# A change to a kernel

A Trainium2 kernel in raw Bass. Each change is traced through the code before it is run; then its result is given, and at the end why.

## The inputs

From the reference program:

~~~python
kernel_name = 'mk_recurrent_d2_jaxref_r8_2ba5a2'
~~~

The reference program's inputs, by name, type and shape:

~~~text
L0_attn_x: float32 [2, 1024, 128]
L0_attn_Wq: float32 [128, 128]
L0_attn_bq: float32 [128]
L0_attn_Wk: float32 [128, 128]
L0_attn_bk: float32 [128]
L0_attn_Wv: float32 [128, 128]
L0_attn_bv: float32 [128]
L0_attn_Wp: float32 [128, 128]
L0_attn_bp: float32 [128]
L0_attn_bias_table: float32 [249, 16]
L0_attn_temperature: float32 [1]
L0_ffn_router_w: float32 [8, 128]
L0_ffn_expert_bias: float32 [8]
L0_ffn_w1: float32 [8, 256, 128]
L0_ffn_w3: float32 [8, 256, 128]
L0_ffn_w2: float32 [8, 128, 256]
L0_ffn_sw1: float32 [2, 256, 128]
L0_ffn_sw3: float32 [2, 256, 128]
L0_ffn_sw2: float32 [2, 128, 256]
L1_attn_W_Q: float32 [128, 128]
L1_attn_W_K: float32 [128, 128]
L1_attn_W_V: float32 [128, 128]
L1_attn_W_O: float32 [128, 128]
L1_ffn_ln1_w: float32 [128]
L1_ffn_ln1_b: float32 [128]
L1_ffn_ln2_w: float32 [128]
L1_ffn_ln2_b: float32 [128]
L1_ffn_smha_sim: float32 [128, 8]
L1_ffn_smha_gates: float32 [8]
L1_ffn_q_proj: float32 [8, 128, 128]
L1_ffn_k_proj: float32 [8, 128, 128]
L1_ffn_v_proj: float32 [8, 128, 128]
L1_ffn_o_proj: float32 [8, 128, 128]
L1_ffn_moe_sim: float32 [128, 8]
L1_ffn_moe_gates: float32 [8]
L1_ffn_w1: float32 [8, 128, 128]
L1_ffn_w2: float32 [8, 128, 128]
~~~

## The kernel

This version passes the check below. Parts that the changes do not touch are left out, as marked.

~~~python
import math
from contextlib import ExitStack
import concourse.bass as bass
from concourse import mybir
F32 = mybir.dt.float32
BF16 = mybir.dt.bfloat16
F32R = mybir.dt.float32r
ALU = mybir.AluOpType
ACT = mybir.ActivationFunctionType
AX = mybir.AxisListType
P = 128
C = 128
BATCH, SEQ = 2, 1024
TOK = BATCH * SEQ
NT = TOK // P
NC = TOK // 512
HEADS, HD = 16, 8
HG = 4
NG = HEADS // HG
GROUPS = BATCH * NG
KT = SEQ // P
PARTS = 3
PAIRS = HG // 2
HALVES = 2 * GROUPS
ROWS = 6 * HD
# ... lines 26 to 28 left out
RINGS, LEAD_RING = (3, 4), 2
# ... lines 30 to 34 left out
LEAD_FROM, LEAD_REST = 10, 8
# ... lines 36 to 68 left out
def lead_parts(first):
    parts, n = [[] for _ in range(LEAD_FROM)] + [[]], 0
    for what in first:
        if what[0] in ("S", "M") and n == 2:
            parts.append([])
            n = 0
        n += what[0] == "S"
        parts[-1].append(what)
    return parts
# ... lines 78 to 80 left out
TAIL = [(HALVES - 2, i) for i in range(4)] + [(HALVES - 1, i) for i in range(8)]
AHEAD = 16
def stands_before(layer, H, stream, ends):
    if layer == 0:
        upto = min(LEAD_SCORES + SCORES_A_HALF * H, KT * HG * 2 * HALVES // 2)
        return [n for n, what in enumerate(stream) if what[0] == "S"][upto - 1] + 1
    return [n for n, what in enumerate(stream) if what[0] == "S"][ends[0] + 14 - 1] + 1
def s_stream(layer):
    stream, late, ends = [], [], []
    for H in range(HALVES):
        for n, what in enumerate(s_units(layer, H)):
# ... lines 92 to 96 left out
        if layer == 1 and H == 0:
            stream += [("K", H), ("M", H)]
            continue
        late += [("K", H, COMBINE_AFTER), ("M", H, MAX_AFTER[layer])]
# ... lines 101 to 103 left out
def second_of_pair(what):
    return what[0] == "S" and what[2] % 2 == 1
def two_halves(layer, H):
    return layer == 0 or H % 2 == 1
def cost(what):
    return what[5] + 60 if what[0] == "S" else 200
def even_steps(stream, first):
    at, plan = first, []
    for H in range(HALVES):
        here = []
        for i in range(len(t_steps(1, H))):
            count = HG if H else (8, 8, 8, 10)[i]
            n, step = 0, []
            while at < len(stream) and (n < count or stream[at][0] != "S"):
# ... lines 118 to 127 left out
def partners(step):
    count = sum(what[0] == "S" for what in step)
    wider = (count - HG) // 2
    slots, n = [[] for _ in range(HG)], 0
    room = [1 + 2 * (wider // HG + (j < wider % HG)) if count else 0 for j in range(HG)]
    j = 0
    for what in step:
# ... lines 135 to 138 left out
def s_plan(layer):
    stream, ends = s_stream(layer)
    if layer == 1:
        first = stands_before(1, 0, stream, ends)
        return stream[:first], even_steps(stream, first)
    marks = [min(stands_before(layer, H, stream, ends), len(stream)) if H + 1 < HALVES else len(stream) for H in range(HALVES)]
    plan = []
    for H in range(HALVES):
        part = stream[marks[H]:marks[H + 1] if H + 1 < HALVES else len(stream)]
        steps = t_steps(layer, H)
# ... lines 149 to 155 stand in the diff
            done += cost(what)
        plan.append(here)
    return stream[:marks[0]], plan
def ring_of(layer):
    first, plan = s_plan(layer)
    place, n = {}, 0
    for what in first + [w for H in plan for step in H for w in step]:
# ... lines 163 to 166 left out
def ring_banks(layer, first, count):
    lead = sum(what[0] != "K" for what in first) if layer == 0 else 0
    banks = [U % (LEAD_RING if U < lead else RINGS[layer]) for U in range(count)]
    before = [max((V for V in range(U) if banks[V] == banks[U]), default=None) for U in range(count)]
    return banks, before
# ... lines 172 to 179 left out
CHAIN_0 = {"hs": 14, "stats": 15, "sqrt": 15, "norm": 16, "z": 17, "split": 19, "rows": 18, "logits": 19, "gate": 20, "comb": 21}
CHAIN_1 = {"hs": 22, "stats": 23, "sqrt": 23, "norm": 23, "z": 26, "split": 29, "rows": 28, "logits": 30, "gate": 31, "comb": 33}
# ... lines 182 to 198 left out
def block_net(nc, a, out):
    ctx = ExitStack()
    with ctx:
# ... lines 202 to 207 left out
        q_dram = [dram(f"q_dram{l}", (GROUPS * HG, ROWS, SEQ), BF16) for l in range(2)]
        k_dram = [dram(f"k_dram{l}", (GROUPS * HG, TROWS, SEQ), BF16) for l in range(2)]
        sum_dram = [dram(f"sum_dram{l}", (HALVES, HG, 512), F32) for l in range(2)]
        drev_dram = dram("drev_dram", (NG, HG, 2, PARTS, DREV), BF16)
        comb_dram = [dram(f"comb_dram{n}", (P, P), F32) for n in range(3)]
        PS = ctx.enter_context(nc.psum_tensor("PS", [P, 8 * 512], F32))
        def bank(n, lo=0, hi=512):
            return PS[:, n * 512 + lo:n * 512 + hi]
        xT = sb("xT", [P, TOK])
        xnT = sb("xnT", [P, TOK])
# ... lines 218 to 229 left out
        wq = sb("wq", [P, 2, C])
        wk = sb("wk", [P, 2, C])
# ... lines 232 to 283 left out
        ztok = at(40, 8).rearrange("p (t c) -> p t c", t=NT)
# ... lines 285 to 289 left out
        q32b, k32b = [at(16, 4), at(24, 4)], [at(20, 4), at(28, 4)]
        sum_rows = combT
        qspb = [bf(k, 6).rearrange("p (a t) -> p a t", a=PARTS) for k in (100, 112)]
        kspb = [bf(k, 6).rearrange("p (a t) -> p a t", a=PARTS) for k in (106, 118)]
        late_pairs = ((q32b[1], qspb[1]), (k32b[1], kspb[1]))
        first_stats = at(24, 1)[:, 0:6 * KT].rearrange("p (t n) -> p t n", t=KT)
# ... lines 296 to 353 left out
        z_ready = sem("z_ready")
        ss_ready, norm_ready = sem("ss_ready"), sem("norm_ready")
        tr_ps, tr_ev = sem("tr_ps"), sem("tr_ev")
        q_ps, k_ps, v_ps = sem("q_ps"), sem("k_ps"), sem("v_ps")
        q_ev, k_ev, v_ev = sem("q_ev"), sem("k_ev"), sem("v_ev")
        hi_done, rest_done, mid_done, split_done = sem("hi_done"), sem("rest_done"), sem("mid_done"), sem("split_done")
# ... lines 360 to 373 left out
        att = [{n: sem(f"{n}{l}") for n in (
            "ld0", "ld1", "ld2", "ld3", "m_ld",
            "ring_full", "ring_free", "st_ps", "e_done", "av_done", "o_ev", "mx_ready", "mp_ready", "v_staged",
            "sum_in", "sum_inv", "sum_out", "rb_in", "r_done", "pj_ps", "pj_ev")}
            for l in range(2)]
# ... lines 379 to 391 left out
        for l in range(2):
# ... lines 393 to 398 left out
            banks, before = ring_banks(l, first_part, count)
# ... lines 400 to 415 left out
        def steps_before(l, H):
            return sum(len(t_steps(l, K)) for K in range(H))
# ... lines 418 to 423 left out
        def turn_bank(what, lo=0, hi=512):
# ... lines 425 to 455 left out
        def store_qk(eng, l, b):
            if l == 1 and b == 1:
                eng.wait_ge(rest_done, 9)
            else:
                eng.wait_ge(split_done, 4 * l + 2 * b + 1)
# ... lines 461 to 466 left out
            if l == 1 and b == 1:
                eng.wait_ge(rest_done, 10)
            else:
                eng.wait_ge(split_done, 4 * l + 2 * b + 2)
# ... lines 471 to 478 left out
        def _(sp):
# ... lines 480 to 482 left out
            first = [(dst[:, 0, :], a[name]) for dst, name in ((wq, "L0_attn_Wq"), (wk, "L0_attn_Wk"), (wv, "L0_attn_Wv"))]
# ... lines 484 to 517 left out
            def max_rows(l, H):
# ... lines 519 to 522 left out
                for j in range(HG):
                    row, first = 64 * (j % 2) + ROWS, 12 * (PAIRS * (j % 2) + j // 2)
                    dst = Qs[l][G][row:row + PARTS, j // 2, 512 * h:512 * (h + 1)].rearrange("p (q t) -> p q t", t=P)
                    sp.dma_start(dst, mrow[first:first + 12, H % 2, :]).then_inc(A["m_ld"], 16)
# ... lines 527 to 616 left out
            sp.wait_ge(split_done, 4)
# ... lines 618 to 639 left out
            def rw_behind(H, *experts):
                sp.wait_ge(att[1]["st_ps"], HG * steps_before(1, H + 1))
# ... lines 642 to 645 left out
            sp.wait_ge(att[1]["st_ps"], HG * steps_before(1, HALVES))
# ... lines 647 to 650 left out
            sp.wait_ge(att[1]["r_done"], HALVES)
# ... lines 652 to 668 left out
        def _(pool):
# ... lines 670 to 699 left out
            def attention(l):
                A = att[l]
                pool.wait_ge(v_ev, 4 if l == 0 else 6)
                def stage(G):
                    if G >= 2:
                        pool.wait_ge(A["av_done"], steps_before(l, 2 * (G - 1)))
                    src = V[:, G, :, :].rearrange("p k (j c) -> p k j c", j=HG)
                    g.tensor_copy(Vst[:, G % 2, :, :, 0:HD], src).then_inc(A["v_staged"], 1)
                def max_parts(H):
# ... lines 709 to 721 left out
                    g.tensor_tensor(part[2], rest, part[1], ALU.subtract).then_inc(A["mp_ready"], 1)
                def normalise(H):
                    G, h = H // 2, H % 2
                    pool.wait_ge(A["rb_in"], 16 * (H + 1))
                    g.tensor_tensor(OT[:, G, 512 * h:512 * (h + 1)], Osb[:, h, :], RB[l][:, h, :], ALU.mult).then_inc(A["r_done"], 1)
# ... lines 727 to 747 left out
                for n, (src, dst) in enumerate(late_pairs):
                    pool.wait_ge(hi_done, 4 + 2 + n + 1)
                    g.tensor_tensor(src, src, dst[:, 0, :], ALU.subtract).then_inc(rest_done, 1)
                max_parts(0)
                for n, (src, dst) in enumerate(late_pairs):
                    pool.wait_ge(mid_done, 4 + 2 + n + 1)
                    g.tensor_tensor(dst[:, 2, :], src, dst[:, 1, :], ALU.subtract).then_inc(rest_done, 1)
# ... lines 755 to 767 left out
            def weights_split(n, half):
# ... lines 769 to 774 left out
                for k in (0, 256):
                    own.link(g.tensor_copy(hi[:, k:k + 256], w[:, k:k + 256]))
                    g.tensor_tensor(lo[:, k:k + 256], w[:, k:k + 256], hi[:, k:k + 256], ALU.subtract).then_inc(ew_split, 1)
# ... lines 778 to 781 left out
            own.link(g.memset(Vst[:, :, :, :, HD:HD + 1], 1.0))
            def weights_lo(q):
                pool.wait_ge(whi_made, q + 1)
                g.tensor_tensor(w_r[:, q % 2, 1, :], w13[:, q % 2, :], w_r[:, q % 2, 0, :], ALU.subtract).then_inc(wlo_made, 1)
            def gate_unit(k):
# ... lines 787 to 789 left out
                if routed(k):
# ... lines 791 to 793 left out
                    g.tensor_tensor(fu[:, k % 4, :], fu[:, k % 4, :], cwb[:, (e - 1) % 2, chunk(part_of(k))], ALU.mult).then_inc(g_made, 1)
            weights_lo(0)
            for c in range(NC):
                part = slice(512 * c, 512 * (c + 1))
                pool.wait_ge(xhi_made, c + 1)
                g.tensor_tensor(x_r[1][:, part], xnT[:, part], x_r[0][:, part], ALU.subtract).then_inc(xlo_made, 1)
            def rest_of_sums():
                pool.wait_ge(comb_stored, 16)
                own.link(g.memset(combT[:, :], 0.0))
                g.affine_select(out=combT[:, :], in_=combT[:, :], compare_op=ALU.not_equal, fill=1.0, base=-HD,
                                pattern=[[-32, HG], [0, 32]], channel_multiplier=1).then_inc(const_done, 1)
            attention(0)
            attention(1)
            pool.wait_ge(mw_hi, 1)
            w = fw[:, 4 * 1024:5 * 1024].rearrange("p (e c) -> p e c", e=EXP)
            g.tensor_tensor(w_e_lo[4], w, w_e_hi[4], ALU.subtract).then_inc(mw_split, 1)
            for c in range(NC):
                pool.wait_ge(n2hi_made, c + 1)
                g.tensor_tensor(n2_r[1][:, chunk(c)], xnT[:, chunk(c)], n2_r[0][:, chunk(c)], ALU.subtract).then_inc(n2lo_made, 1)
        @block.scalar
        def _(act):
            s = nc.scalar
            def copies(first, dst, count_from):
                for c in range(NC):
                    act.wait_ge(tr_ps, count_from + c + 1)
                    s.activation(dst(c), bank(first + c), ACT.Copy).then_inc(tr_ev, 1)
            def split_hi(l, b):
                part = slice(b * SEQ, (b + 1) * SEQ)
                pairs = ((q32b[b], qspb[b]), (k32b[b], kspb[b])) if l else (
                    (q32[:, part], qsp[:, :, part]), (k32[:, part], ksp[:, :, part]))
                for n, (src, dst) in enumerate(pairs):
                    act.wait_ge(q_ev if n == 0 else k_ev, 4 * l + 2 * b + 2)
                    s.activation(dst[:, 0, :], src, ACT.Copy).then_inc(hi_done, 1)
                for n, (src, dst) in enumerate(pairs):
                    act.wait_ge(rest_done, 4 * l + 2 * b + n + 1)
                    s.activation(dst[:, 1, :], src, ACT.Copy).then_inc(mid_done, 1)
            def rows_out(n, b_rows):
                act.wait_ge(rows_ps, n + 1)
                s.activation(lrow[n], bank(b_rows), ACT.Copy).then_inc(rows_ev, 1)
# ... lines 833 to 836 left out
            def attention(l, loads):
                A = att[l]
                def evac(H):
                    act.wait_ge(A["av_done"], steps_before(l, H + 1))
                    if H >= 2:
                        act.wait_ge(A["r_done"], H - 1)
                    s.activation(Osb[:, H % 2, :], bank(7), ACT.Copy).then_inc(A["o_ev"], 1)
                m = 0
                if -1 in loads:
                    loads[-1]()
                if l == 0:
                    for k in range(2, UNITS):
                        gate_half(k)
                    act.wait_ge(y_done, UNITS)
                    for c in range(NC):
                        s.activation(n1T[:, chunk(c)], bank(4 + c), ACT.Silu).then_inc(y_ev, 1)
                for H in range(HALVES):
                    if H in loads:
# ... lines 855 to 861 stand in the diff
                        for j in range(HG):
                            act.wait_ge(A["st_ps"], m + 1)
                            w = 512 - off
                            s.activation(Pr[:, m % 8, 0:w], st_bank(l, m, 0, w), ACT.Exp).then_inc(A["e_done"], 1)
                            m += 1
                        if H >= 1 and i == 0:
                            evac(H - 1)
                        if l == 1 and H == GATE_HALF + 2 and i == 1:
                            gate_exps(2)
                        if l == 1 and (H, i) in TAIL[:EXP]:
                            upper_part(TAIL.index((H, i)))
                evac(HALVES - 1)
            def upper_part(x):
                act.wait_ge(x_made, x + 1)
                wait_unit_used(act, x)
                s.activation(unit_x(x)[0], Xe[x % 2], ACT.Copy).then_inc(ehi_made, 1)
# ... lines 878 to 887 left out
            def weights_hi(q):
# ... lines 889 to 891 left out
                s.activation(w_r[:, q % 2, 0, :], w13[:, q % 2, :], ACT.Copy).then_inc(whi_made, 1)
# ... lines 893 to 902 left out
            copies(0, lambda c: xnT[:, 512 * c:512 * (c + 1)], 4)
            act.wait_ge(w_in, 16 * FIRST_LOADS)
            for b in range(BATCH):
                for c in (2 * b, 2 * b + 1):
                    act.wait_ge(k_ps, c + 1)
                    s.activation(k32[:, 512 * c:512 * (c + 1)], bank(c), ACT.Identity, bias=bk).then_inc(k_ev, 1)
# ... lines 909 to 911 left out
            for c in range(NC):
                part = slice(512 * c, 512 * (c + 1))
                s.activation(x_r[0][:, part], xnT[:, part], ACT.Copy).then_inc(xhi_made, 1)
# ... lines 915 to 927 left out
            attention(0, {
                2: second_batch, 3: lambda: next_group(0, 4, (2, 3)),
                4: lambda: next_group(0, 5, (0, 1)), 5: lambda: next_group(0, 5, (2, 3)),
                6: lambda: next_group(0, 6, (0, 1)), 7: lambda: next_group(0, 6, (2, 3)),
                8: lambda: next_group(0, 7, (0, 1)), 9: lambda: next_group(0, 7, (2, 3))})
            for b in range(BATCH):
# ... lines 934 to 942 stand in the diff
                s.activation(n1T[:, 512 * c:512 * (c + 1)], bank(4 + c), ACT.Identity, bias=ln_b[0], scale=ln_w[0]).then_inc(tr_ev, 1)
            act.wait_ge(tr_ev, 20)
            s.activation(zz.rearrange("p t c -> p (t c)"), n1T[:, :], ACT.Square).then_inc(sq_ready, 1)
            rows_out(1, 4)
            root_squares(1)
            def first_batch():
                act.wait_ge(qk_stored[1][0], 16 * 12)
                next_group(1, 2)
            def later_batch():
                act.wait_ge(z_ready, 12)
# ... lines 953 to 956 left out
            def last_rows():
                act.wait_ge(comb_stored, 32)
                act.wait_ge(att[1]["st_ps"], HG * steps_before(1, HALVES - 2))
# ... lines 960 to 965 left out
            attention(1, {
                -1: first_batch, 1: lambda: next_group(1, 3), 2: later_batch,
# ... lines 968 to 970 left out
                HALVES - 2: last_rows})
            def projected(c):
                act.wait_ge(att[1]["pj_ps"], c + 1)
                if c == 0:
                    act.wait_ge(att[1]["v_staged"], GROUPS)
                s.activation(sT1[:, 512 * c:512 * (c + 1)], bank((3, 7)[c % 2]), ACT.Copy).then_inc(att[1]["pj_ev"], 1)
            def second_qv(n):
                b, c, first = n // 2, n % 2, 4 * (n % 2)
                act.wait_ge(x_used, EXP * (n + 1))
                s.activation(qT[b][:, chunk(c)], bank(first), ACT.Copy, scale=1.0 / math.sqrt(C)).then_inc(x_ev, 1)
                s.activation(vT[b][:, chunk(c)], bank(first + 2), ACT.Copy).then_inc(x_ev, 1)
            for x in range(EXP, NC * EXP):
                upper_part(x)
                if x in (EXP, EXP + 1):
                    projected(x - EXP)
                if x == EXP + 1:
                    second_qv(0)
                if x == 2 * EXP + 1:
                    projected(2)
                    projected(3)
# ... lines 991 to 993 left out
            def chain(b, plan, n):
                if n == plan["hs"]:
                    for c in (2 * b, 2 * b + 1):
                        wait_turn(act, ("hs", c))
                        dst = xtok2[b][:, 4 * (c % 2):4 * (c % 2) + 4, :].rearrange("p t c -> p (t c)")
                        s.activation(dst, turn_bank(("hs", c)), ACT.Copy).then_inc(read_sem(("hs", c)), 1)
                    if b == 0:
                        act.wait_ge(fw_in, 16 * 6)
                        w = fw[:, 4 * 1024:5 * 1024].rearrange("p (e c) -> p e c", e=EXP)
                        s.activation(w_e_hi[4], w, ACT.Copy).then_inc(mw_hi, 1)
                if n == plan["sqrt"]:
# ... lines 1005 to 1007 left out
                if n == plan["z"]:
                    for c in (2 * b, 2 * b + 1):
                        wait_turn(act, ("z", c))
                        s.activation(xnT[:, chunk(c)], turn_bank(("z", c)), ACT.Identity, bias=ln_b[1], scale=ln_w[1])\
# ... lines 1012 to 1014 left out
                    s.activation(zz2[b], xnT[:, b * SEQ:(b + 1) * SEQ], ACT.Square).then_inc(sq_ready, 1)
                if n == plan["split"]:
                    act.wait_ge(o1_ps, 4)
                    for c in (2 * b, 2 * b + 1):
                        s.activation(n2_r[0][:, chunk(c)], xnT[:, chunk(c)], ACT.Copy).then_inc(n2hi_made, 1)
                if n == plan["rows"]:
                    wait_turn(act, ("rows", b))
                    s.activation(lrow2[b], turn_bank(("rows", b)), ACT.Copy).then_inc(read_sem(("rows", b)), 1)
# ... lines 1023 to 1027 left out
            for i in range(STEPS):
                if (i - VALUES_AT - 1) % 4 == 0 and 0 <= (i - VALUES_AT - 1) // 4 < NC:
                    n = (i - VALUES_AT - 1) // 4
                    act.wait_ge(o1_ps, n + 1)
                    s.activation(attnT[:, chunk(n)], bank(6), ACT.Copy).then_inc(o1_ev, 1)
# ... lines 1033 to 1040 left out
                if 2 <= i < TILES + 2:
# ... lines 1042 to 1045 left out
                    for part in range(1 + half):
# ... lines 1047 to 1049 left out
                        s.activation(PT[half][:, k0:k1, (qt % 4) * P:(qt % 4 + 1) * P],
                                     turn_bank(what, 0, (k1 - k0) * P).rearrange("p (k q) -> p k q", q=P), ACT.Copy).then_inc(read_sem(what), 1)
                chain(0, CHAIN_0, i)
                chain(1, CHAIN_1, i)
            for b in range(BATCH):
                for u in range(2 * EXP):
                    U = 16 * b + u
# ... lines 1057 to 1067 left out
            for c in range(NC):
                act.wait_ge(fin_ps, c + 1)
                s.activation(otok[:, 4 * c:4 * c + 4, :].rearrange("p t c -> p (t c)"), bank(c), ACT.Copy).then_inc(fin_ev, 1)
        @block.vector
        def _(dve):
# ... lines 1073 to 1075 left out
            def layer_norm(n, src, dst, ready=None):
# ... lines 1077 to 1090 left out
                for t in range(NT):
                    ins = v.tensor_scalar(dst[:, t, :], src[:, t, :], mean[:, t:t + 1], rs[:, t:t + 1], ALU.subtract, ALU.mult)
                    if t % 4 == 3:
                        ins.then_inc(z_ready, 1)
# ... lines 1095 to 1107 left out
            def scaled(b, n, src, dst):
# ... lines 1109 to 1111 left out
                for t in range(KT * b, KT * (b + 1)):
                    ins = v.tensor_scalar(dst[:, t, :], src[:, t, :], small[:, 0, t:t + 1], small[:, 2, t:t + 1], ALU.subtract, ALU.mult)
                    if t % 4 == 3:
                        ins.then_inc(z_ready, 1)
            def batch_norm(b, st):
                for c in (2 * b, 2 * b + 1):
                    dve.wait_ge(tr_ps, 8 + 4 * b + c % 2 + 1)
                    v.tensor_copy(xtok[:, 4 * c:4 * c + 4, :].rearrange("p t c -> p (t c)"), bank(row_bank(c))).then_inc(tr_ev, 1)
                dve.wait_ge(tr_ev, 8 + 4 * b + 2)
                moments(b, st, xtok)
                scaled(b, 2 + 2 * b, xtok, ztok)
                dve.wait_ge(z_ready, 4 * b + 6)
                moments(b, st, ztok)
            def normal_again(b):
                scaled(b, 3 + 2 * b, ztok, zz)
            def split_rest(l, b):
                part = slice(b * SEQ, (b + 1) * SEQ)
                pairs = ((q32b[b], qspb[b]), (k32b[b], kspb[b])) if l else (
                    (q32[:, part], qsp[:, :, part]), (k32[:, part], ksp[:, :, part]))
                for n, (src, dst) in enumerate(pairs):
                    dve.wait_ge(hi_done, 4 * l + 2 * b + n + 1)
                    v.tensor_tensor(src, src, dst[:, 0, :], ALU.subtract).then_inc(rest_done, 1)
                for n, (src, dst) in enumerate(pairs):
                    dve.wait_ge(mid_done, 4 * l + 2 * b + n + 1)
                    v.tensor_tensor(dst[:, 2, :], src, dst[:, 1, :], ALU.subtract).then_inc(split_done, 1)
# ... lines 1137 to 1160 left out
            def gate_shift(n):
# ... lines 1162 to 1172 left out
                v.tensor_tensor(gated[:, :, :], src[:, :, :], per_token(small[:, 7, tokens(n)], n), ALU.subtract).then_inc(gx_ready, 1)
            def gate_weights(n):
# ... lines 1175 to 1181 left out
                v.tensor_tensor(comb[:, :, :].rearrange("p e t -> p t e"), gated[:, :, :], per_token(small[:, 9, tokens(n)], n),
                                ALU.mult).then_inc(comb_ready, 1)
# ... lines 1184 to 1199 left out
            def gate_logits(n):
# ... lines 1201 to 1205 left out
                own.link(v.tensor_tensor(lg[:, :, :], raw, per_token(gl[:, n, 128:144], n), ALU.mult))
                own.link(v.tensor_tensor(lg[:, :, :], lg[:, :, :], per_expert(gl[:, n, 144:152], n), ALU.mult))
                own.link(v.tensor_tensor(lg[:, :, :], lg[:, :, :], per_expert(erow[:, n, :], n), ALU.subtract))
# ... lines 1209 to 1216 left out
            def second_logits(b):
# ... lines 1218 to 1223 left out
                own.link(v.tensor_tensor(lg[:, :, :], raw, per_token(part[:, 64:72], n), ALU.mult))
                own.link(v.tensor_tensor(lg[:, :, :], lg[:, :, :], per_expert(part[:, 72:80], n), ALU.mult))
                own.link(v.tensor_tensor(lg[:, :, :], lg[:, :, :], per_expert(erow[:, 2, :], n), ALU.subtract))
# ... lines 1227 to 1230 left out
            def second_stats(b):
# ... lines 1232 to 1240 left out
                own.link(v.tensor_scalar(m_, d_, 0.5, None, ALU.mult))
                own.link(v.tensor_tensor(d_, st[:, :, 1], st[:, :, 4], ALU.subtract))
                own.link(v.scalar_tensor_tensor(d_, d_, 0.25, d_, ALU.mult, ALU.mult))
                own.link(v.tensor_tensor(v_, st[:, :, 2], st[:, :, 5], ALU.add))
                own.link(v.scalar_tensor_tensor(v_, v_, 1.0 / C, d_, ALU.mult, ALU.add))
                v.tensor_scalar(v_, v_, LN_EPS, None, ALU.add).then_inc(var_ready, 1)
            def second_norm(b):
# ... lines 1248 to 1250 left out
                for t in range(KT):
                    n = KT * b + t
                    ins = v.tensor_scalar(ztok2[b][:, t, :], xtok2[b][:, t, :], small[:, 0, n:n + 1], small[:, 2, n:n + 1], ALU.subtract, ALU.mult)
                    if t % 4 == 3:
                        ins.then_inc(z_ready, 1)
# ... lines 1256 to 1270 left out
            def unit(x, end):
                if x < end:
                    if x == 0:
                        dve.wait_ge(att[1]["av_done"], steps_before(1, HALVES - 2))
                    if x >= 2:
                        dve.wait_ge(elo_made, x - 1)
                    unit_rows(dve, x)
                    tok = chunk(x // EXP)
                    v.tensor_tensor(Xe[x % 2], n1T[:, tok], rwb[x % EXP][:, tok], ALU.mult).then_inc(x_made, 1)
                if x >= 1 and x != EXP or x == end:
# ... lines 1281 to 1287 stand in the diff
                        if what[0] == "K":
                            H = what[1]
                            par = H % 2
                            if two_halves(l, H):
                                dve.wait_ge(A["ring_free"], last_s(l, H))
                                v.tensor_tensor(mneg[:, par, :], mx[:, par, 0, :], mx[:, par, 1, :], ALU.min).then_inc(A["mx_ready"], 1)
                            continue
                        U = place[l][what]
# ... lines 1296 to 1321 left out
                for H in range(HALVES):
                    for i in range(len(t_steps(l, H))):
# ... lines 1324 to 1329 left out
                        if l == 1 and H == GATE_HALF + 1 and i == 6:
                            gate_shift(1)
                        if l == 1 and H == GATE_HALF + 3 and i == 0:
                            gate_weights(1)
                        sequence(unit_plan[l][H][i])
                        if l == 1 and (H, i) in TAIL[:EXP + 1]:
# ... lines 1336 to 1341 stand in the diff
            layer_norm(1, xtok, ztok, x_ready)
            dve.wait_ge(w_in, 16 * FIRST_LOADS)
            own.link(v.tensor_scalar(qscale, temp, 0.1, 10.0, ALU.max, ALU.min))
            own.link(v.tensor_scalar(qscale, qscale, math.sqrt(C), None, ALU.mult))
            own.link(v.reciprocal(qscale, qscale))
            dve.wait_ge(router_in, 32)
            own.link(v.memset(dfull[:, :], 0.0))
            own.link(v.tensor_scalar(dfull[:, DREV - 1 - REL:DREV - 1], tblr[:, :], tblr[:, 0:1], qscale[0:HEADS, :],
                                     ALU.subtract, ALU.mult))
            own.link(v.tensor_copy(dpart[:, 0, :], dfull[:, :]))
            own.link(v.tensor_tensor(dfull[:, :], dfull[:, :], dpart[:, 0, :], ALU.subtract))
            own.link(v.tensor_copy(dpart[:, 1, :], dfull[:, :]))
            v.tensor_tensor(dpart[:, 2, :], dfull[:, :], dpart[:, 1, :], ALU.subtract).then_inc(setup_done, 1)
            def values(l, first):
                for c in range(NC):
# ... lines 1357 to 1359 left out
                    src = bank(first + c).rearrange("p (k g c) -> p k g c", k=4, g=NG)
# ... lines 1361 to 1365 left out
            for b in range(BATCH):
                for c in (2 * b, 2 * b + 1):
                    dve.wait_ge(q_ps, c + 1)
                    v.tensor_scalar(q32[:, 512 * c:512 * (c + 1)], bank(4 + c), bq, qscale, ALU.add, ALU.mult).then_inc(q_ev, 1)
                split_rest(0, b)
# ... lines 1371 to 1376 left out
            def ffn_unit(k):
# ... lines 1378 to 1381 left out
                v.tensor_tensor(fu[:, k % 4, :], bank(3), ft[:, k % 2, :], ALU.mult).then_inc(u_made, 1)
# ... lines 1383 to 1386 left out
            gate_shift(0)
            ffn_unit(2)
            gate_weights(0)
            ffn_unit(3)
            gate_out(0)
            dve.wait_ge(gate_exp, 1)
# ... lines 1393 to 1399 stand in the diff
                dve.wait_ge(y_ev, c + 1)
                own.link(v.scalar_tensor_tensor(n1T[:, part], bank(c), bp, n1T[:, part], ALU.add, ALU.mult))
                v.tensor_tensor(xT[:, part], xT[:, part], n1T[:, part], ALU.add).then_inc(att[0]["pj_ev"], 1)
            def normalised(b):
                for c in (2 * b, 2 * b + 1):
                    dve.wait_ge(tr_ps, 10 + 4 * b + c % 2 + 1)
                    v.tensor_copy(xnT[:, 512 * c:512 * (c + 1)], bank((0, 4)[b] + c % 2)).then_inc(tr_ev, 1)
# ... lines 1407 to 1432 stand in the diff
            normal_again(1)
            batch_values(1)
            invert_sums = attention(1)
            def values_back(b):
                for c in range(2):
                    dve.wait_ge(vt_ps, b * 2 + c + 1)
                    v.tensor_copy(vtok[b][:, 4 * c:4 * c + 4, :].rearrange("p k c -> p (k c)"), value_bank(b, c)).then_inc(vt_ev, 1)
            dve.wait_ge(att[1]["av_done"], steps_before(1, HALVES))
# ... lines 1441 to 1443 left out
            for x in range(EXP, NC * EXP + 1):
                unit(x, NC * EXP)
                if x == EXP + 1:
                    invert_sums(HALVES - 1)
# ... lines 1448 to 1456 left out
            for i in range(STEPS):
                if i in SUMS_AT:
                    n = SUMS_AT[i]
                    dve.wait_ge(ox_used, EXP * (n + 1))
                    v.tensor_tensor(hsT[:, chunk(n)], bank(7), xnT[:, chunk(n)], ALU.add).then_inc(hs_ev, 1)
# ... lines 1462 to 1467 left out
                if 1 <= i <= TILES:
# ... lines 1469 to 1472 left out
                    v.tensor_scalar(P1[q % 2][:, 0:w], P1[q % 2][:, 0:w], small[:, 6, q:q + 1], None, ALU.mult).then_inc(s1_p, 1)
                for n, e in MULTIPLY.get(i, ()):
# ... lines 1475 to 1478 left out
                    v.tensor_tensor(Xo[:, x % 4, :], attnT[:, chunk(n)], rwb[e][:, chunk(n)], ALU.mult).then_inc(ox_made, 1)
                chain(0, CHAIN_0, i)
                chain(1, CHAIN_1, i)
            for b in range(BATCH):
                for u in range(2 * EXP):
# ... lines 1484 to 1490 left out
                    v.tensor_tensor(gg[:, U % 4, :], ga[:, U % 4, :], rwb[e][:, chunk(2 * b + c)], ALU.mult).then_inc(i_g, 1)
# ... lines 1492 to 1494 left out
            for c in range(NC):
                part = slice(512 * c, 512 * (c + 1))
                dve.wait_ge(fin_silu, c + 1)
                own.link(v.tensor_tensor(hsT[:, part], hsT[:, part], sT1[:, part], ALU.mult))
                v.tensor_tensor(hsT[:, part], hsT[:, part], xT[:, part], ALU.add).then_inc(fin_x, 1)
        @block.tensor
        def _(pe):
            def mm(out_, lhsT, rhs, start=True, stop=True):
                return nc.tensor.matmul(out_, lhsT, rhs, start=start, stop=stop)
            def split_mm(out_, w, x, start=True, stop=True):
                mm(out_, w[0], x[0], start=start, stop=False)
                mm(out_, w[0], x[1], start=False, stop=False)
                return mm(out_, w[1], x[0], start=False, stop=stop)
            def transposes(src, first, ready, chunks=range(NC)):
                for c in chunks:
                    ready(c)
                    for k in range(4):
                        ins = nc.tensor.transpose(bank(first + c, P * k, P * (k + 1)), src(4 * c + k), ident[:, :])
                    ins.then_inc(tr_ps, 1)
            def project_qk(l, q_first, k_first, ready):
                for b in range(BATCH):
                    for w, first, done in ((wq, q_first, q_ps), (wk, k_first, k_ps)):
                        for c in (2 * b, 2 * b + 1):
                            ready(c)
                            mm(bank(first + c), w[:, l, :], xnT[:, 512 * c:512 * (c + 1)]).then_inc(done, 1)
# ... lines 1520 to 1547 left out
            def attention(l):
# ... lines 1549 to 1571 left out
                def add_in_turn(adds, done):
                    for n in range(len(adds[0])):
                        for dst, weights, moving in (adds[0][n], adds[1][n]):
                            ins = mm(dst, weights, moving, start=False, stop=n == len(adds[0]) - 1)
                            if n == len(adds[0]) - 1:
                                ins.then_inc(done, 1)
# ... lines 1578 to 1580 left out
                def ring_unit(what):
                    if what[0] == "K":
                        return
                    U = place[l][what]
# ... lines 1585 to 1616 left out
                    if what[0] == "M":
                        mm(bank(ring_bank[l][U], 0, P)[0:48, :], mparts[:, what[1] % 2, :], identb[:, :]).then_inc(A["ring_full"], 1)
# ... lines 1619 to 1640 left out
                def st_main(H, i, j, alone):
# ... lines 1642 to 1644 left out
                    if m >= ST_BANKS[l]:
                        pe.wait_ge(A["e_done"], m - ST_BANKS[l] + 1)
# ... lines 1647 to 1663 left out
                def both(H, i, j, what):
# ... lines 1665 to 1672 left out
                    keys, queries = st_adds(H, i, j, st_bank(l, m)), s_adds(what, dst)
                    ins = st_main(H, i, j, not keys)
                    if not keys:
                        ins.then_inc(A["st_ps"], 1)
                    wait_ring(U)
                    ins = s_main(what, dst, not queries)
                    if not queries:
                        ins.then_inc(A["ring_full"], 1)
                    for n in range(2):
                        for adds, done in ((keys, A["st_ps"]), (queries, A["ring_full"])):
                            if adds:
                                dst, weights, moving = adds[n]
                                ins = mm(dst, weights, moving, start=False, stop=n == 1)
                                if n == 1:
                                    ins.then_inc(done, 1)
                def av_step(H, i):
                    steps = t_steps(l, H)
                    kt, off = steps[i]
                    G = H // 2
                    n = steps_before(l, H) + i
                    pe.wait_ge(A["e_done"], HG * (n + 1))
# ... lines 1694 to 1699 left out
                    for j in range(HG):
                        ins = mm(PS[32 * j:32 * (j + 1), 7 * 512 + off:8 * 512], Vst[:, G % 2, kt, j, :],
                                 Pr[:, (HG * n + j) % 8, 0:512 - off], start=i == 0, stop=i == len(steps) - 1)
# ... lines 1703 to 1717 left out
                else:
                    for what in first_units[l][:AHEAD]:
                        ring_unit(what)
                    pe.wait_ge(k_ev, 8)
                    pe.wait_ge(v_ev, 8)
                    transposes(lambda t: zz[:, t, :], 4, lambda c: pe.wait_ge(z_ready, (7, 8, 11, 12)[c]))
                    for what in first_units[l][AHEAD:]:
                        ring_unit(what)
                    pe.wait_ge(tr_ev, 20)
# ... lines 1727 to 1729 left out
                for H in range(HALVES):
                    pe.wait_ge(A["m_ld"], 64 * (H + 1))
                    for i in range(len(t_steps(l, H))):
                        todo = unit_plan[l][H][i]
                        n = len(todo)
                        slots = partners(todo) if l else [todo[n * j // HG:n * (j + 1) // HG] for j in range(HG)]
                        for j in range(HG):
                            behind = slots[j]
                            if l and behind and behind[0][0] == "S":
                                both(H, i, j, behind[0])
                                behind = behind[1:]
                            else:
                                st_step(H, i, j)
                            if j == 2 and before:
                                av_step(*before)
                            for what in behind:
                                ring_unit(what)
# ... lines 1747 to 1777 stand in the diff
                        t = KT * b + 4 * c + k
                        ins = mm(bank((0, 6)[b] + c, P * k, P * (k + 1)), xnT[:, t * P:(t + 1) * P], wv[:, 1, :])
                    ins.then_inc(v_ps, 1)
            def expert_unit(x, projections=range(3)):
                n, e = x // EXP, x % EXP
                if 0 in projections:
# ... lines 1784 to 1792 left out
            def project_out(l, c, dst):
# ... lines 1794 to 1796 left out
                for g in range(NG):
                    ins = mm(dst, wo[:, l, g, :], OT[:, (c // 2) * NG + g, 512 * (c % 2):512 * (c % 2 + 1)],
# ... lines 1799 to 1802 left out
            transposes(lambda t: ztok[:, t, :], 0, lambda c: pe.wait_ge(z_ready, c + 1))
            pe.wait_ge(w_in, 16 * FIRST_LOADS)
            project_qk(0, 4, 0, lambda c: pe.wait_ge(tr_ev, 4 + c + 1))
            project_v(0, 4, lambda c: pe.wait_ge(q_ev, c + 1))
            pe.wait_ge(k_ev, 4)
            pe.wait_ge(router_in, 32)
            gate_rows(0, xnT, 0, 1)
            def columns(k, first):
                return slice(first + 128 * (k % 2), first + 128 * (k % 2) + 128)
# ... lines 1812 to 1825 left out
            def down_product(k):
                if routed(k):
                    pe.wait_ge(g_made, gated_before(k) + 1)
                else:
                    pe.wait_ge(u_made, k + 1)
                e = expert_of(k)
                if k % (2 * NC) == 0:
                    pe.wait_ge(w2_in[e % 4], 16 * (e // 4 + 1))
                mm(bank(4 + part_of(k)), w2[:, e % 4, columns(k, 0)], fu[:, k % 4, :], start=e == 0 and k % 2 == 0,
# ... lines 1835 to 1854 stand in the diff
            queries_keys(1)
            pe.wait_ge(q_ev, 8)
            token_values(1)
            pe.wait_ge(v_ev, 6)
            attention(1)
            def value_transposes(b):
# ... lines 1861 to 1864 left out
            for x in range(EXP, NC * EXP):
                if x == EXP:
                    project_out(1, 0, bank(3))
                    pe.wait_ge(att[1]["o_ev"], HALVES)
                    project_out(1, 1, bank(7))
                    pe.wait_ge(att[1]["e_done"], HG * steps_before(1, HALVES))
# ... lines 1871 to 1888 left out
            def scores(i):
# ... lines 1890 to 1894 left out
                for k0 in range(0, w, 512):
                    k1 = min(w, k0 + 512)
                    ins = mm(PS[:, lo + k0:lo + k1], qT[b][:, qt * P:(qt + 1) * P], kT[b][:, k0:k1], stop=k1 != w)
                ins = mm(PS[:, lo + w - P:lo + w], identb[:, :], mask_qk[:, :], start=False)
# ... lines 1899 to 1909 left out
            def attended(n):
# ... lines 1911 to 1919 left out
                for kt in range(4 * half + 4):
                    off = max(0, kt - 4 * half) * P
                    ins = mm(bank(6, off, 512), vtok[b][:, kt, :], PT[half][:, kt, off:512], start=kt == 0, stop=kt == 4 * half + 3)
                ins.then_inc(o1_ps, 1)
            def second_chain(b, plan, n):
# ... lines 1925 to 1932 left out
                if n == plan["z"]:
                    for c in (2 * b, 2 * b + 1):
                        pe.wait_ge(z_ready, 12 + c + 1)
# ... lines 1936 to 1949 left out
                if n == plan["logits"]:
# ... lines 1951 to 1956 left out
                    mm(turn_bank(what, free, free + EXP), ones[:, :], simsq[:, 1, :]).then_inc(turn_full, 1)
# ... lines 1958 to 1964 left out
            for i in range(STEPS):
# ... lines 1966 to 1973 left out
                for n, e in MULTIPLY.get(i - 1, ()):
# ... lines 1975 to 1978 left out
                    mm(bank(7), fwo[:, e, :], Xo[:, x % 4, :], start=e == 0, stop=e == EXP - 1).then_inc(ox_used, 1)
# ... lines 1980 to 1986 left out
            for b in range(BATCH):
                pe.wait_ge(n2lo_made, 2 * (b + 1))
                for u in range(2 * EXP + MOE_LAG):
# ... lines 1990 to 1997 left out
                    if u >= MOE_LAG:
# ... lines 1999 to 2003 left out
                        mm(bank(6 + c), fw2[:, e, :], gg[:, D % 4, :], start=e == 0, stop=e == EXP - 1).then_inc(i_used, 1)
# ... lines 2005 to 2040 left out
~~~

## The check

Each version is built for the chip and then run in the instruction-level simulator with its race detector on. The run must end, and the outputs must be finite and agree with the reference within bounds. A version can fail by a data race, a semaphore race, a deadlock, NaN or inf, wrong values, a read of memory that it has not written, or a refusal by the build. The simulator fills memory that was never written with NaN and refuses most reads of bytes that still belong to an earlier tile. The race detector takes semaphore waits and drains, with what follows from them, as order. Queue order serves between TensorE's matmuls and transposes, except in the row-tile case below; on another engine it does not order a compute instruction's write after an earlier compute instruction's read, whatever the distance. It also counts as data races, when nothing orders them, two engines on one PSUM bank and 32-partition quadrant, reads included; two matmuls from different row tiles of one tiling mode into one bank and quadrant; and two Pool instructions in which different Q7 cores both read or both write the same 16 partitions, the cores being counted from each operand's start partition. A wait on an engine's compute instruction covers its earlier compute instructions. Most reads of SBUF or PSUM bytes last written under another tensor's name are refused, padding included.

## Change 1, to the kernel above

~~~diff
--- before.py
+++ after.py
@@ -149,7 +149,7 @@
         t_total, total = sum(512 - off for _, off in steps), sum(cost(x) for x in part)
         here, done, i, t_done = [[] for _ in steps], 0, 0, 512 - steps[0][1]
         for what in part:
-            while i < len(steps) - 1 and done * t_total >= total * t_done and not (layer == 0 and second_of_pair(what)):
+            while H < HALVES - 2 and i < len(steps) - 1 and done * t_total >= total * t_done and not (layer == 0 and second_of_pair(what)):
                 i += 1
                 t_done += 512 - steps[i][1]
             here[i].append(what)
@@ -855,7 +855,7 @@
                         loads[H]()
                     for i, (kt, off) in enumerate(t_steps(l, H)):
                         n = steps_before(l, H) + i
-                        if l == 0 and H == HALVES - 1 and i == 6:
+                        if l == 0 and H == HALVES - 2 and i == 6:
                             batch_root(0, 2)
                         if n >= 2:
                             act.wait_ge(A["av_done"], n - 1)
@@ -934,9 +934,11 @@
                 if b:
                     batch_root(1, 4)
                 batch_root(b, 3 + 2 * b)
+                if b == 0:
+                    continue
                 for c in range(2):
-                    act.wait_ge(k_ps, 4 + 2 * b + c + 1)
-                    s.activation(k32b[b][:, 512 * c:512 * (c + 1)], bank((6, 4)[b] + c), ACT.Copy).then_inc(k_ev, 1)
+                    act.wait_ge(k_ps, 6 + c + 1)
+                    s.activation(k32b[1][:, 512 * c:512 * (c + 1)], bank(4 + c), ACT.Copy).then_inc(k_ev, 1)
                 split_hi(1, b)
             for c in range(NC):
                 act.wait_ge(tr_ps, 16 + c + 1)
@@ -1281,7 +1283,7 @@
                     hi, lo = unit_x(x - 1)
                     dve.wait_ge(ehi_made, x)
                     v.tensor_tensor(lo, Xe[(x - 1) % 2], hi, ALU.subtract).then_inc(elo_made, 1)
-            def attention(l):
+            def attention(l, behind=None):
                 A = att[l]
                 def sequence(units):
                     for what in units:
@@ -1336,6 +1338,8 @@
                             unit(TAIL.index((H, i)), EXP)
                         if H >= 1 and i == sum_step(l, H):
                             invert(H - 1)
+                        if behind and H >= HALVES - 2:
+                            behind(KT * (H - HALVES + 2) + i)
                 return invert
             def x_ready(c):
                 dve.wait_ge(x_in[c], 16)
@@ -1393,7 +1397,6 @@
             own.link(v.tensor_scalar(gl[:, 0, 0:2 * EXP], gl[:, 0, 0:2 * EXP], 1.0, None, ALU.add))
             own.link(v.reciprocal(erow[:, 1:3, :].rearrange("p a e -> p (a e)"), gl[:, 0, 0:2 * EXP]))
             v.tensor_tensor(simsq[:, :, :], router[:, 1:3, 0:EXP], router[:, 1:3, 0:EXP], ALU.mult).then_inc(setup_done, 1)
-            attention(0)
             def projected(c):
                 dve.wait_ge(att[0]["pj_ps"], c + 1)
                 part = slice(512 * c, 512 * (c + 1))
@@ -1407,26 +1410,49 @@
             def queries(b):
                 for c in range(2):
                     dve.wait_ge(q_ps, 4 + 2 * b + c + 1)
-                    v.tensor_scalar(q32b[b][:, 512 * c:512 * (c + 1)], bank((4, 6)[b] + c), 1.0 / math.sqrt(HD), None, ALU.mult).then_inc(q_ev, 1)
+                    v.tensor_scalar(q32b[b][:, 512 * c:512 * (c + 1)], bank(((2, 0), (6, 7))[b][c]), 1.0 / math.sqrt(HD), None, ALU.mult).then_inc(q_ev, 1)
             def batch_values(b):
                 dve.wait_ge(att[0]["v_staged"], GROUPS)
                 for c in range(2):
                     dve.wait_ge(v_ps, 4 + 2 * b + c + 1)
                     dst = V[:, b * NG:(b + 1) * NG, 4 * c:4 * c + 4, :].rearrange("p g k c -> p k g c")
                     v.tensor_copy(dst, bank((0, 6)[b] + c).rearrange("p (k g c) -> p k g c", k=4, g=NG)).then_inc(v_ev, 1)
-            projected(0)
-            projected(1)
-            batch_norm(0, first_stats)
-            normalised(0)
-            normal_again(0)
+            def keys():
+                for c in range(2):
+                    dve.wait_ge(k_ps, 4 + c + 1)
+                    v.tensor_copy(k32b[0][:, 512 * c:512 * (c + 1)], bank((1, 2)[c])).then_inc(k_ev, 1)
+            def split_alone(n):
+                src, dst = ((q32b[0], qspb[0]), (k32b[0], kspb[0]))[n]
+                dve.wait_ge((q_ev, k_ev)[n], 6)
+                v.tensor_copy(dst[:, 0, :], src).then_inc(hi_done, 1)
+                dve.wait_ge(hi_done, 5 + n)
+                v.tensor_tensor(src, src, dst[:, 0, :], ALU.subtract).then_inc(rest_done, 1)
+                dve.wait_ge(rest_done, 5 + n)
+                v.tensor_copy(dst[:, 1, :], src).then_inc(mid_done, 1)
+                dve.wait_ge(mid_done, 5 + n)
+                v.tensor_tensor(dst[:, 2, :], src, dst[:, 1, :], ALU.subtract).then_inc(split_done, 1)
+            def first_batch(n):
+                if n in (4, 5):
+                    projected(n - 4)
+                if n == 5:
+                    batch_norm(0, first_stats)
+                if n == KT:
+                    normalised(0)
+                if n == KT + 1:
+                    queries(0)
+                if n == KT + 2:
+                    keys()
+                    split_alone(0)
+                if n == KT + 3:
+                    batch_values(0)
+                    split_alone(1)
+            attention(0, first_batch)
             dve.wait_ge(last_sums, 1)
             own.link(v.reciprocal(RB[0][:, 1, :], bank(3)))
             v.tensor_tensor(OT[:, GROUPS - 1, 512:1024], Osb[:, 1, :], RB[0][:, 1, :], ALU.mult).then_inc(last_norm, 1)
+            normal_again(0)
             projected(2)
-            queries(0)
-            split_rest(1, 0)
             projected(3)
-            batch_values(0)
             batch_norm(1, stats[:, KT:NT, :])
             normalised(1)
             queries(1)
@@ -1747,31 +1773,43 @@
                             if l == 1 and (H, i) in TAIL[2:EXP + 2] and j != 2:
                                 expert_unit(TAIL.index((H, i)) - 2, {0: (0,), 1: (1,), 3: (2,)}[j])
                         before = (H, i)
-                        if l == 0 and H == HALVES - 1:
-                            first_projection(i)
+                        if l == 0 and H >= HALVES - 2:
+                            first_batch(KT * (H - HALVES + 2) + i)
                 av_step(*before)
                 pe.wait_ge(A["ring_free"], n_units[l])
-            def first_projection(i):
-                if i == 0:
+            def first_batch(n):
+                if n == 1:
                     pe.wait_ge(att[0]["ring_free"], n_units[0])
                     pe.wait_ge(att[0]["r_done"], HALVES // 2)
-                if i < 4:
-                    c = i // 2
-                    for g in (2 * (i % 2), 2 * (i % 2) + 1):
+                if 1 <= n < 5:
+                    c, g0 = (n - 1) // 2, 2 * ((n - 1) % 2)
+                    for g in (g0, g0 + 1):
                         ins = mm(bank(c), wo[:, 0, g, :], OT[:, g, 512 * c:512 * (c + 1)], start=g == 0, stop=g == NG - 1)
-                    if i % 2:
+                    if g0:
                         ins.then_inc(att[0]["pj_ps"], 1)
-                if i in (3, 4):
-                    token_rows(i - 3)
+                if n in (4, 5):
+                    token_rows(n - 4)
+                if n == KT:
+                    transposes(lambda t: ztok[:, t, :], 0, lambda c: pe.wait_ge(z_ready, 4 + c + 1), (0, 1))
+                if n == KT + 1:
+                    pe.wait_ge(tr_ev, 12)
+                    queries_keys(0, (0,))
+                if n == KT + 2:
+                    pe.wait_ge(q_ev, 5)
+                    queries_keys(0, (1,))
+                if n == KT + 3:
+                    pe.wait_ge(k_ev, 5)
+                    token_values(0)
             def token_rows(c):
                 pe.wait_ge(att[0]["pj_ev"], c + 1)
                 transposes(lambda t: xT[:, t * P:(t + 1) * P], row_bank(c) - c, nothing, (c,))
             def nothing(c):
                 pass
-            def queries_keys(b):
-                for w, first, done in ((wq, (4, 6)[b], q_ps), (wk, (6, 4)[b], k_ps)):
+            def queries_keys(b, parts=(0, 1)):
+                for n in parts:
+                    w, banks, done = (wq, ((2, 0), (6, 7))[b], q_ps) if n == 0 else (wk, ((1, 2), (4, 5))[b], k_ps)
                     for c in range(2):
-                        mm(bank(first + c), w[:, 1, :], xnT[:, 1024 * b + 512 * c:1024 * b + 512 * (c + 1)]).then_inc(done, 1)
+                        mm(bank(banks[c]), w[:, 1, :], xnT[:, 1024 * b + 512 * c:1024 * b + 512 * (c + 1)]).then_inc(done, 1)
             def token_values(b):
                 for c in range(2):
                     for k in range(4):
@@ -1835,20 +1873,15 @@
                    stop=e == FFN_SEQ - 1 and k % 2 == 1).then_inc(y_done, 1)
             pe.wait_ge(v_ev, 4)
             attention(0)
-            transposes(lambda t: ztok[:, t, :], 0, lambda c: pe.wait_ge(z_ready, 4 + c + 1), (0, 1))
             pe.wait_ge(att[0]["o_ev"], HALVES)
-            pe.wait_ge(tr_ev, 10)
+            pe.wait_ge(att[0]["e_done"], HG * steps_before(0, HALVES))
             pe.wait_ge(const_done, 2)
             mm(bank(3), sum_rows[:, :], Osb[:, 1, :]).then_inc(last_sums, 1)
+            pe.wait_ge(k_ev, 6)
             project_out(0, 2, bank(2))
-            pe.wait_ge(tr_ev, 12)
-            pe.wait_ge(att[0]["e_done"], HG * steps_before(0, HALVES))
-            queries_keys(0)
             project_out(0, 3, bank(3))
-            token_values(0)
             token_rows(2)
             token_rows(3)
-            pe.wait_ge(q_ev, 6)
             transposes(lambda t: ztok[:, t, :], 2, lambda c: pe.wait_ge(z_ready, 6 + c + 1), (2, 3))
             pe.wait_ge(tr_ev, 16)
             pe.wait_ge(k_ev, 6)
~~~

### Trace

1. Hunks in order.
 - `s_plan`: layer 0 units of H=14 and H=15 all fall in step 0 of their half.
 - ACT: `batch_root(0, 2)` moves from H=15, i=6 to H=14, i=6.
 - ACT after attention(0): key copy and `split_hi` remain for b=1 only (banks 4, 5, k_ps 7 and 8).
 - DVE `attention` gains a `behind` callback, run for H≥14 with n=8(H-14)+i.
 - DVE: `queries` has new banks; `keys`, `split_alone` and `first_batch` are new; attention(0) is called after their definitions. `normal_again(0)` moves behind `last_norm`.
 - PE: `first_batch(n)` spreads projection, rows, transposes, q, k and v over H=14 and H=15. Banks are 0, 1, 2; `queries_keys` takes parts.
 - PE after attention(0): those pieces go, and waits on e_done and k_ev 6 stand earlier.

2. The plan. `marks[15]` is `len(stream)`, so H=15 gets nothing, and all of `stream[marks[14]:]` goes to `here[0]` of H=14. Layer 0 has 8 steps a half (n uses KT). The PE reaches `first_batch(1)` after step (14,1) and waits ring_free for `n_units[0]`. The DVE runs the same list in its own step (14,0), so that wait can be met. If M(15) is in the list, the PE waits there for Pool's max parts, and Pool may stand in `normalise(13)`, which needs the DVE's later `invert(13)`. Pool's loop is in lines 727 to 747, left out; this stays open as a smaller risk.

3. PE and DVE in turn for n=1..5. PE n=1,2 multiplies groups 0,1 then 2,3 into bank 0 and gives pj_ps 1; n=3,4 gives bank 1 and pj_ps 2. The first has `start=g == 0`, the last `stop=g == NG - 1`, over two calls; only the first clears the bank's bits. r_done 8 covers OT groups 0-3, both halves. PE n=4 `token_rows(0)` wants pj_ev 1, given by DVE n=4. PE n=5 wants pj_ev 2, given by DVE n=5 before `batch_norm` waits for tr_ps 9 and 10. No circle.

4. Does `batch_norm(0)` at DVE n=5 hang on ACT? It needs the root that ACT computes ahead of the exponentials of (14,6). ACT reaches that after st_ps of step 5 and earlier av_done, which the PE supplies; its waits for the DVE include the ring wait of step 2 and those of `token_rows`. The latter are met in step 3. The second root, `batch_root(0,3)`, comes after ACT's attention; the DVE asks for it only in `normal_again(0)`, now also after attention. Closed.

5. z_ready. Layer norm gives 1-4, `batch_norm(0)` 5 and 6, `normal_again(0)` 7 and 8, `batch_norm(1)` 9 and 10 and `normal_again(1)` 11 and 12. PE n=8 waits 5 and 6; chunks 2, 3 wait 9 and 10; zz waits `(7, 8, 11, 12)`. The numbers hold after the move.

6. Banks for n=8..11. Transposes write banks 0 and 1, after z_ready 5, a DVE instruction later than the row copies. DVE reads them as tr_ev 11 and 12. PE n=9 waits tr_ev 12 and writes q into banks 2 and 0. DVE n=9 reads them, q_ev 5 and 6. PE n=10 waits q_ev 5, which frees bank 2, and writes k into banks 1 and 2; bank 1 was freed by tr_ev 12. PE n=11 waits k_ev 5, which covers the DVE's earlier q_ev 6 (bank 0) and frees bank 1; v goes into banks 0 and 1. Afterwards `pe.wait_ge(k_ev, 6)` precedes `project_out(0, 2, bank(2))`. Bank 3 is a score bank, covered by the e_done wait. The banks come out clean.

7. Counts of the split. `split_alone(0)`: hi_done 5, rest_done 5, mid_done 5, split_done 5; `split_alone(1)` makes each 6. Every in-place step waits on the one before, as the Trainium skill's VectorE page demands for same-engine read after write. ACT's `split_hi(1, 1)` waits q_ev 8 and k_ev 8, then makes hi_done 7 and 8; Pool waits for `4 + 2 + n + 1`, that is 7 and 8. k_ev: DVE gives 5 and 6, ACT 7 and 8 behind the PE's k_ev wait. No mixed increments. The new operands are PSUM or SBUF reads by VectorE with SBUF outputs, which are legal.

8. Early SBUF writes. `q32b[0]` at 16-20, `k32b[0]` at 20-24 and the split pairs at 100-112 are now written while H=15 runs. What else holds those ranges in layer 0 stands in lines 232 to 283 and 285 to 289, left out. Likewise the load wait for `wq[:, 1]`, `wk[:, 1]` and `wv[:, 1]` is not printed; if it stood in `project_out`, the new reads precede it. Both stay open.

9. V. `batch_values(0)` overwrites groups 0-3 after v_staged 8, so layer 0 has copied all groups. V itself is ordered.

10. Who uses v_ev 6? Pool's `attention(1)` begins `pool.wait_ge(v_ev, 4 if l == 0 else 6)`. Its `stage(G)` waits av_done only `if G >= 2`, and then on layer 1's own semaphore. `stage(0)` writes slot 0 of `Vst`, last read by layer 0's G=6 (H=12, 13); the PE ran `av_step` of (13,7) inside (14,0), so v_ev 6 still covers that. `stage(1)` writes slot 1, which layer 0's G=7 reads for H=14 and H=15.

11. Before the change, the PE issued `token_values(0)` after `av_step(*before)` of (15,7), so v_ev 6 implied that every read of `Vst` slot 1 had ended. Now v is produced at n=11, after (15,3), and the DVE gives v_ev 6 there. The `av_step` calls for (15,3) through (15,7) are still to come, each reading `Vst[:, 1, kt, j, :]`.

12. Can something else hold Pool back? Its last layer 0 work visible is `normalise`; half 15 is done by the DVE (`last_norm`), and half 14 hangs on `invert(14)`, issued in H=15 at `sum_step`, not on (15,7). Pool's late pairs wait hi_done 7, which is late enough, but they come after the unseen lines in which layer 1's first stages probably stand; the v_ev wait at the top fits stages called at once. If `stage(1)` stands before the late pairs, Pool's write to slot 1 is unordered with TensorE's reads for (15,4..7).

13. Weighing. Banks, counts and the PE/DVE interlock close. The strongest fault is the lost order of `Vst` slot 1: the wait on v_ev 6 no longer carries the end of layer 0's products. A race report is the expected first failure; a hang through M(15) and an aliased buffer rank lower. The placement of `stage(1)` is unseen, so a pass remains possible.

Verdict before the run: it fails with a data race (chance of passing: 42 in 100).

### Result

The version passed the check. It also gave the right result on a Trainium2 chip.

## Why change 1 passed

A near version deadlocked:

~~~text
DeadlockException: Deadlock detected!
simulate(): machine quiescent with 21 timeline(s) still parked — deadlock:
  core 0 I-1123: parked on SemWait { wait: SyncWait { sync_type: semaphore, id: 185, ant_name: Some("rb_in0"), wait_mode: sem_ge_imm, wait_value: Some(240), wait_reg: None }, receive_overhead_ns: 35 }
  core 0 I-12284: parked on SemWait { wait: SyncWait { sync_type: semaphore, id: 174, ant_name: Some("ring_free0"), wait_mode: sem_ge_imm, wait_value: Some(528), wait_reg: None }, receive_overhead_ns: 12 }
[cut]
~~~

From that version to this one:

~~~diff
--- before.py
+++ after.py
@@ -150,5 +150,5 @@
         here, done, i, t_done = [[] for _ in steps], 0, 0, 512 - steps[0][1]
         for what in part:
-            while i < len(steps) - 1 and done * t_total >= total * t_done and not (layer == 0 and second_of_pair(what)):
+            while H < HALVES - 2 and i < len(steps) - 1 and done * t_total >= total * t_done and not (layer == 0 and second_of_pair(what)):
                 i += 1
                 t_done += 512 - steps[i][1]
~~~

The fragile place is the PE's wait in the new `first_batch`: at n = 1, after step (14,1), it executes `pe.wait_ge(att[0]["ring_free"], n_units[0])` before writing banks 0 and 1. The count covers every layer 0 ring unit: 512 score units plus, by count, 16 maximum units make the 528 in the message. `ring_free` can reach 528 only if the PE has already issued all of them.

`marks[15]` is `len(stream)`, so half 15 has no units and half 14 holds the rest. With the added `H < HALVES - 2`, the while loop never advances `i` in half 14. All its units land in `here[0]`, are issued during step (14,0), and precede the wait.

The near version lacks only that condition. Its loop moves half 14's `M(15)` to a later step, so the PE stops on `ring_free0` at 528 while that unit stands behind the wait in its own queue. The message shows the wait parked at 528; that `M(15)` stands behind it follows from the plan. The other line, `rb_in0` at 240, is 16 × 15: Pool in `normalise(14)`, whose half cannot finish while the PE is parked. It is a consequence. The deciding rule comes from the code: an in-order queue cannot wait for its own later work.

The trace in hindsight. Steps 10 and 11 hold: `pool.wait_ge(v_ev, 4 if l == 0 else 6)` no longer implies the end of half 15's products. Steps 12 and 13 went wrong in weight: they took it as probable that `stage(1)` stands ahead of the late pairs. Step 12 also names the exposed reads as (15,4..7), where step 11 rightly has (15,3) through (15,7). Step 12 had itself noted the later gate, `pool.wait_ge(hi_done, 4 + 2 + n + 1)`. Traced back, `hi_done` 7 needs `q_ev` 8, from `queries(1)`, which the DVE issues after waiting on `last_sums`. The PE issues that matmul after `av_step(*before)` and the `o_ev` wait for all halves, so Pool work behind this gate is ordered after every read of `Vst` slot 1. That `stage(1)` stands behind it is likely; the clean run agrees.

Step 2 read the ring wait correctly but did not ask what the plan would do without the new condition. Its worry over M(15) did not occur in the run. Steps 3 to 7 hold on recount.

To carry over. When a wait for a whole stream's count moves earlier in an engine's queue, check that the plan places every unit which that engine must issue for the count ahead of the wait. When a moved increment weakens one wait, follow the later waits before the dependent write too.
